# A change to a kernel

A Trainium2 kernel in raw Bass. Each change is traced through the code before it is run; then its result is given, and at the end why.

## The inputs

From the reference program:

~~~python
kernel_name = 'mk_xattn_seq_d1_seqx_r4_95ed9b'
~~~

The reference program's inputs, by name, type and shape:

~~~text
x: float32 [4, 512, 512]
ctx_2048: float32 [4, 512, 512]
mask_BxS2_bf1: bool [4, 512]
L0_xattn_ln1_w: float32 [512]
L0_xattn_ln1_b: float32 [512]
L0_xattn_q_w: float32 [512, 512]
L0_xattn_q_b: float32 [512]
L0_xattn_k_w: float32 [512, 512]
L0_xattn_k_b: float32 [512]
L0_xattn_v_w: float32 [512, 512]
L0_xattn_v_b: float32 [512]
L0_xattn_cproj_w: float32 [512, 512]
L0_xattn_cproj_b: float32 [512]
L0_xattn_ln2_w: float32 [512]
L0_xattn_ln2_b: float32 [512]
L0_xattn_fc_w: float32 [512, 2048]
L0_xattn_fc_b: float32 [2048]
L0_xattn_proj_w: float32 [2048, 512]
L0_xattn_proj_b: float32 [512]
~~~

## The kernel

This version passes the check below. Parts that the changes do not touch are left out, as marked.

~~~python
import concourse.bass as bass
from concourse import mybir
from contextlib import ExitStack
def cross_attention_block(nc: bass.Bass, x, ctxT, mask, vecs, q_w, k_w, v_w, c_w, c_b, fc_w, pj_w, pj_b, out):
    F32 = mybir.dt.float32
    R = mybir.dt.float32r
    U8 = mybir.dt.uint8
    ALU = mybir.AluOpType
    ACT = mybir.ActivationFunctionType
    AX = mybir.AxisListType
    B = 4
    SCALE = 1.0 / float(32 ** 0.5)
    EPS = 1e-5
    NS = 16
    NF = 16
    NI = 4 * NS
    NJ = B * NF
    ctx = ExitStack()
    with ctx:
        def sb(name, shape, dt):
            return ctx.enter_context(nc.sbuf_tensor(name, shape, dt))
        BIG = sb("BIG", [128, 24576], R)
        with nc.sbuf_tensor("WK", [128, 8192], R) as WK:
            pass
        with nc.sbuf_tensor("Pt", [128, 6, 2, 512], F32) as Pt, nc.sbuf_tensor("HN", [128, 4, 512], F32) as HN:
            pass
        SLX = sb("SLX", [128, 8192], R)
# ... lines 28 to 35 stand in the diff
        R0 = sb("R0", [128, 4, 512], F32)
        R1 = sb("R1", [128, 4, 512], F32)
        R2 = sb("R2", [128, 4, 512], F32)
        FU = sb("FU", [128, 2, 512], F32)
# ... lines 40 to 43 left out
        vec = cols[:, 0:28].rearrange("p (v k) -> p v k", k=4)
# ... lines 45 to 50 left out
        mx = sb("mx", [128, 2, 16], F32)
        rc = sb("rc", [128, 16], F32)
        mT = sb("mT", [16, 128], R)
        def part(base, off, k):
            return base[:, off:off + 2048].rearrange("p (k n) -> p k n", k=k)
        WV = [part(BIG, i * 2048, 4) for i in range(2)]
        WKQ = [part(WK, i * 2048, 4) for i in range(4)]
        CT = [[part(BIG, 4096 + (2 * i + s) * 2048, 4) for s in range(2)] for i in range(2)]
        XT = [[part(BIG, 12288 + (2 * i + s) * 2048, 4) for s in range(2)] for i in range(2)]
        QK = [BIG[:, 20480 + i * 1024:20480 + (i + 1) * 1024].rearrange("p (s n) -> p s n", s=2) for i in range(4)]
        WC = [part(BIG, 20480 + i * 2048, 4) for i in range(2)]
        STK = [[part(BIG, 4096 * i + s * 2048, 4) for s in range(2)] for i in (1, 3, 2)]
        AT = [part(BIG, 16384 + s * 2048, 4) for s in range(2)]
        YT = [YT0, YT1]
        LN = [HN, R0, R0, R0]
# ... lines 66 to 71 left out
        def bank(i):
            return ps[i // 2][:, i % 2, :]
        qs = nc.dram_tensor("qs", (NS, 2, 4, 32, 512), F32, kind="Internal").ap()
        ks = nc.dram_tensor("ks", (NS, 2, 4, 32, 512), F32, kind="Internal").ap()
        hd = nc.dram_tensor("hd", (16, 128, 512), F32, kind="Internal").ap()
# ... lines 77 to 79 left out
        cv = ctxT.rearrange("b (k p) n -> b p k n", p=128)
# ... lines 81 to 84 left out
        RAW_X = [(3, 0), (2, 1), (0, 2), (2, 2)]
# ... lines 86 to 99 stand in the diff
            for h in range(parts):
                S[f"d_raw{i}{h}"] = ctx.enter_context(nc.semaphore(f"s_d_raw{i}{h}"))
        class Lane:
# ... lines 103 to 105 left out
            def wait_ge(self, name, n):
# ... lines 107 to 152 stand in the diff
            if hp and m >= 27:
                return "v_ac", m - 26
            return "g_ac", 2 * m + hp + 1 if m < 27 else m + 28
# ... lines 156 to 164 left out
        def _(eng):
# ... lines 166 to 170 left out
            def store_qk(b, g, which):
                kq = 8 * b + g + (4 if which else 0)
                n = kq % 4
                scr = (ks, qs)[which]
                for h, done in ((0, "a_qh"), (1, "v_ql")):
                    sp.wait_ge(done, kq + 1)
                    eng.dma_start(scr[4 * b + g, h].rearrange("j d t -> (j d) t"),
                                  QK[n][:, h, :].bitcast(F32)).then_inc(S[f"d_qk{n}"], 16)
            def load_stack(s):
                n = s % 3
# ... lines 181 to 187 stand in the diff
                else:
                    sp.wait_ge("p_ra", last_s2(s - 3))
                sp.wait_ge(f"d_qk{s % 4}", 32 * (2 * (s // 4) + 2))
                sp.wait_ge("d_mk", 16)
# ... lines 192 to 196 left out
                    "o (a t) -> o a t", a=1).broadcast_to([1, 4, 512])).then_inc(sem, 16)
# ... lines 198 to 203 stand in the diff
                    sp.wait_ge("p_pv", 48)
                else:
                    sp.wait_ge(*lows(f - 2))
                eng.dma_start(RW[:, n, 0:512].rearrange("p (k n) -> p k n", k=4),
                              kp(fc_w)[:, :, f * 128:(f + 1) * 128]).then_inc(S[f"d_w{n}"], 16)
# ... lines 209 to 215 stand in the diff
                    sp.wait_ge("p_ym", 4 * (b - 1))
                for c in range(4):
                    sp.wait_ge(f"d_hd{c}", 16 * (b + 1))
                    eng.dma_start(LN[b][:, c, :], hd[4 * b + c]).then_inc(S[f"d_h{c}"], 16)
# ... lines 220 to 234 left out
            sp.wait_ge("v_lo", 9)
            sp.wait_ge("g_lo", 1)
            load_raw(2, xv[1], 2)
# ... lines 238 to 243 stand in the diff
                    load_stack(0)
                if b == 0:
                    sp.wait_ge("p_tr", 4)
                    load_raw(3, cv[2], 2)
# ... lines 248 to 263 left out
            for i in range(NI):
                s, kc = divmod(i, 4)
                b = i // 16
                if kc == 0 and s >= 1 and s + 2 < NS:
                    load_stack(s + 2)
                for m in range(4):
# ... lines 270 to 287 stand in the diff
                    load_slab(1)
                if i in SLABS:
                    load_slab(SLABS.index(i) + 2)
            sp.wait_ge("g_xc", 16)
            eng.dma_start(cbt[:, :], pj_b.partition_broadcast(128)).then_inc(S["d_pb"], 16)
            load_slab(6)
            for i in range(NJ + 1):
                b, f = divmod(i, NF)
                if i >= 1 and f == 0:
                    for c in range(4):
                        sp.wait_ge("v_o", 4 * (b - 1) + c + 1)
# ... lines 299 to 305 stand in the diff
                if i == 9:
# ... lines 307 to 320 left out
        def _(eng):
            pe = Lane(eng)
            def mm3(outp, a, b, first, last):
# ... lines 324 to 350 stand in the diff
                    if which:
                        pe.wait_ge("v_hi", 5)
                        if h:
                            pe.wait_ge("a_hi", 7)
# ... lines 355 to 357 left out
                    else:
                        pe.wait_ge("a_hi", 5 + h)
                        if h:
# ... lines 361 to 373 stand in the diff
                pe.wait_ge("cst", 2)
                pe.wait_ge("v_nm", 4 * (b + 1))
                for k in range(4):
                    if b:
                        pe.wait_ge("v_fu", 4 * (b - 1) + k + 1)
                    for c in range(4):
# ... lines 380 to 416 stand in the diff
                s, kc = divmod(i, 4)
                b, g = divmod(s, 4)
                pe.wait_ge("a_ra", RA[("s2", i, 3)] + 1)
                pe.wait_ge("a_v", 4 * (b + 1))
                if kc == 0:
# ... lines 422 to 432 stand in the diff
                i = 4 * s + kc
                pe.wait_ge("cst", 3)
                pe.wait_ge(*added(i, 0))
                pe.wait_ge(*added(i, 1))
                if kc == 1:
# ... lines 438 to 444 stand in the diff
            def cproj(b, c, outp):
                pe.wait_ge("v_wc", 4)
                pe.wait_ge("a_ah", 4 * b + 4)
                pe.wait_ge("g_al", 4 * b + 4)
                for k in range(4):
                    ins = mm3(outp, [a[:, k, c * 128:(c + 1) * 128] for a in AT], [w[:, k, :] for w in WC], k == 0, k == 3)
                return ins
            def y_turn(b, k, bk):
                for c in range(4):
                    ins = eng.transpose(bk[:, c * 128:(c + 1) * 128], LN[b][:, c, k * 128:(k + 1) * 128], ident[:, :])
                return ins
            def fc(i):
# ... lines 457 to 466 left out
                for k in range(4):
                    ins = mm3(bank(4 + i % 2), [sl[h][:, k * 128:(k + 1) * 128] for h in range(2)],
                              [Y[:, h, k, :] for h in range(2)], k == 0, k == 3)
                ins.then_inc(S["p_fc"], 1)
            def pj(i):
# ... lines 472 to 474 left out
                for c in range(4):
                    if f == 0:
                        if b:
                            pe.wait_ge("v_o", 4 * (b - 1) + c + 1)
                        else:
                            pe.wait_ge("a_ra", NA)
# ... lines 481 to 504 stand in the diff
                    if b == 3 and g == 2:
                        turn_maxima(0)
                    proj_T(b, g, 1)
# ... lines 508 to 542 stand in the diff
                if i < NJ:
# ... lines 544 to 548 left out
                if 2 <= i < 6:
                    if i < 4:
# ... lines 551 to 563 stand in the diff
        @block.scalar
        def _(eng):
            act = Lane(eng)
# ... lines 567 to 573 stand in the diff
                                   ACT.Copy).then_inc(S["a_hi"], 1)
            def x_high(b):
                for k in range(4):
                    act.wait_ge("v_fu", 4 * b + k + 1)
# ... lines 578 to 607 stand in the diff
                act.wait_ge("v_at", s + 1)
# ... lines 609 to 618 stand in the diff
                if s:
                    act.wait_ge("v_at", s)
# ... lines 621 to 626 stand in the diff
                g = HN[:, n, :] if i < 12 else R1[:, n, :]
                act.wait_ge("p_fc", i + 1)
# ... lines 629 to 639 left out
            for h in range(2):
                act.wait_ge(f"d_raw2{h}", 16)
                eng.activation(WKQ[0][:, 2 * h:2 * h + 2, :], raw[2][:, 2 * h:2 * h + 2, :], ACT.Copy).then_inc(S["a_hi"], 1)
# ... lines 643 to 651 stand in the diff
                    qk_high(b, g, 0)
# ... lines 653 to 656 left out
                for g in range(4):
                    if b == 3 and g == 2:
                        copy_maxima(0)
# ... lines 660 to 669 stand in the diff
                    turn = MAXIMA[4 * i + m][1]
                    if turn is not None:
# ... lines 672 to 683 stand in the diff
                    act.wait_ge("d_wc", 16)
                    for n in range(4):
                        act.wait_ge(f"d_qk{n}", 256)
# ... lines 687 to 702 left out
        def _(eng):
            dve = Lane(eng)
            def statistics(src, slot, n, c):
                eng.bn_stats(st[:, c, :], src[:, c, :]).then_inc(S["v_bn"], 1)
# ... lines 707 to 712 left out
            def norm(src, slot, n, c):
                dve.wait_ge("g_rs", n + 1)
                eng.tensor_scalar(src[:, c, :], src[:, c, :], mv[:, slot, c, 0:1], rs[:, slot, c:c + 1],
                                  ALU.subtract, ALU.mult).then_inc(S["v_nm"], 1)
            def x_norm(b):
# ... lines 718 to 722 left out
                for c in range(4):
                    norm(raw[i], b % 2, b, c)
            def x_affine(b):
                dve.wait_ge("d_vec", 16)
# ... lines 727 to 733 stand in the diff
                        dve.wait_ge("g_xl", 4 * (b - 1) + k + 1)
                    eng.tensor_scalar(R2[:, k, :], bank(k), vec[:, 0, k:k + 1], vec[:, 1, k:k + 1],
# ... lines 736 to 756 stand in the diff
# ... lines 757 to 762 left out
            def divide_c(s):
# ... lines 764 to 767 left out
                eng.tensor_tensor(R1[:, 3, :], R1[:, 0, :], R1[:, 2, :], ALU.mult).then_inc(S["v_at"], 1)
            def split_slab(f):
                sl = slab(f)
# ... lines 771 to 777 stand in the diff
                    dve.wait_ge("p_ra", NA)
                else:
                    dve.wait_ge("p_pv", NI)
# ... lines 781 to 794 left out
                eng.tensor_copy(WV[0][:, h:h + 1, :], raw[0][:, h:h + 1, :]).then_inc(S["v_hi"], 1)
# ... lines 796 to 809 left out
            eng.tensor_scalar(mf, R2[0:4, 0, 0:128].bitcast(U8), 1.0, None, ALU.subtract).then_inc(S["v_mf"], 1)
            dve.wait_ge("v_mf", 1)
            eng.tensor_scalar(mf, mf, 2.0 ** 127, None, ALU.mult).then_inc(S["v_mf"], 1)
# ... lines 813 to 821 stand in the diff
                    if b == 0 and g == 2:
                        x_affine(0)
# ... lines 824 to 831 stand in the diff
                    qk_low(b, g, 1)
# ... lines 833 to 857 stand in the diff
                    r = (2 * i + 1) % 6
# ... lines 859 to 883 stand in the diff
            split_slab(5)
            for i in range(NJ + 1):
                b, f = divmod(i, NF)
# ... lines 887 to 910 left out
                    eng.tensor_tensor(R2[:, c, :], bank(6 + i % 2), R2[:, c, :], ALU.add).then_inc(S["v_cp"], 1)
# ... lines 912 to 930 left out
        def _(eng):
            pool = Lane(eng)
            def low(dst, src, high, name):
                eng.tensor_tensor(dst, src, high.bitcast(F32), ALU.subtract).then_inc(S[name], 1)
# ... lines 935 to 937 left out
                eng.tensor_tensor(rs[:, slot, :], ve[:, slot, :], mh[:, :], ALU.pow).then_inc(S["g_rs"], 1)
# ... lines 939 to 942 left out
            def ctx_low(b):
                i = RAW_C[b][0]
                for h in range(2):
# ... lines 946 to 951 stand in the diff
            def y_low(b, k):
                pool.wait_ge("a_xh", 16 + 4 * b + k + 1)
                low(YT[b % 2][:, 1, k, :], FU[:, k % 2, :], YT[b % 2][:, 0, k, :], "g_xl")
# ... lines 955 to 976 left out
            for b in (2, 3):
# ... lines 978 to 986 stand in the diff
                        pool.wait_ge("a_ra", RA[("s2", i, 2 * hp + 1)] + 1)
                        if i == 1:
                            pool.wait_ge("p_tr", 16)
                        else:
                            pool.wait_ge("p_sm", i // 2)
                        eng.tensor_tensor(R0[:, 2 * hp:2 * hp + 2, :], Pt[:, (r - 2) % 6, :, :], Pt[:, r, :, :],
# ... lines 993 to 1008 stand in the diff
            slab_low(5)
            for i in range(NJ):
                b, f = divmod(i, NF)
# ... lines 1012 to 1021 left out
                        eng.tensor_tensor(R2[:, c, :], R2[:, c, :], cbt[:, :], ALU.add).then_inc(S["g_hb"], 1)
# ... lines 1023 to 1030 left out
def kernel(**inputs):
# ... lines 1032 to 1043 left out
    for n, a in data.items():
        a = _np.ascontiguousarray(a)
        arrays[f"in_{n}"] = a
        args.append(nc.dram_tensor(f"in_{n}", a.shape, _mybir.dt.from_np(a.dtype), kind="ExternalInput").ap())
    args.append(nc.dram_tensor("out_0", (4, 512, 512), _mybir.dt.float32, kind="ExternalOutput").ap())
# ... lines 1049 to 1051 left out
~~~

## The check

Each version is built for the chip and then run in the instruction-level simulator with its race detector on. The run must end, and the outputs must be finite and agree with the reference within bounds. A version can fail by a data race, a semaphore race, a deadlock, NaN or inf, wrong values, a read of memory that it has not written, or a refusal by the build. The simulator fills memory that was never written with NaN and refuses most reads of bytes that still belong to an earlier tile.

## Change 1, to the kernel above

~~~diff
--- before.py
+++ after.py
@@ -28,8 +28,11 @@
         with nc.sbuf_tensor("RAWY", [128, 2, 4, 512], F32) as RAWY:
             pass
         YT0 = sb("YT0", [128, 2, 4, 512], R)
-        with nc.sbuf_tensor("V", [128, 16, 512], F32) as V:
-            pass
+        with nc.sbuf_tensor("V", [128, 2, 4, 512], F32) as V:
+            with nc.sbuf_tensor("CF", [128, 2, 4, 512], F32) as CF:
+                pass
+            with nc.sbuf_tensor("CV", [128, 2, 4, 512], R) as CV:
+                pass
         RW = sb("RW", [128, 2, 1024], F32)
         YT1 = sb("YT1", [128, 2, 4, 512], R)
         HR = sb("HR", [128, 2, 2, 512], R)
@@ -86,14 +89,14 @@
         RAW_C = [(1, 0), (1, 1), (3, 1), (1, 2)]
         S = {}
         for name in ("cst",
-                     "p_pj", "p_tr", "p_ra", "p_rb", "p_pv", "p_sm", "p_cp", "p_ym", "p_fc", "p_pr",
-                     "a_hi", "a_v", "a_qh", "a_xh", "a_ra", "a_pv", "a_ab", "a_ah", "a_wc", "a_g",
+                     "p_pj", "p_un", "p_tr", "p_ra", "p_rb", "p_pv", "p_sm", "p_cp", "p_ym", "p_fc", "p_pr",
+                     "a_hi", "a_cv", "a_v", "a_qh", "a_xh", "a_ra", "a_pv", "a_ab", "a_ah", "a_wc", "a_g",
                      "v_hi", "v_lo", "v_bn", "v_ag", "v_ve", "v_nm", "v_mf", "v_fu", "v_ql", "v_rb", "v_t1", "v_rc",
                      "v_t2", "v_at", "v_wc", "v_ac", "v_sh", "v_sl", "v_hh", "v_hl", "v_o", "v_cp",
-                     "g_rs", "g_lo", "g_xl", "g_ac", "g_al", "g_xc", "g_sl", "g_hb",
+                     "g_rs", "g_lo", "g_cv", "g_xl", "g_ac", "g_al", "g_xc", "g_sl", "g_hb",
                      "d_vec", "d_m8", "d_mk", "d_on", "d_cb", "d_pb", "d_wc", "d_m"):
             S[name] = ctx.enter_context(nc.semaphore("s_" + name))
-        for name, n in (("d_st", 3), ("d_qk", 4), ("d_xr", 4), ("d_hd", 4), ("d_h", 4), ("d_hb", 4), ("d_o", 4), ("d_w", 2)):
+        for name, n in (("d_st", 3), ("d_qk", 4), ("d_xr", 4), ("d_hd", 4), ("d_h", 4), ("d_hb", 4), ("d_o", 4), ("d_cv", 4), ("d_w", 2)):
             for i in range(n):
                 S[f"{name}{i}"] = ctx.enter_context(nc.semaphore(f"s_{name}{i}"))
         for i, parts in enumerate((4, 4, 2, 2)):
@@ -107,46 +110,73 @@
                 if self.met.get(name, 0) < n:
                     self.eng.wait_ge(S[name], n)
                     self.met[name] = n
-        def evicted(u):
-            b, n = divmod(u, 12)
+        def product_no(b, n):
+            return n if b == 0 else 8 * b + n
+        def made(b, n):
+            return "p_pj", product_no(b, n) + 1
+        def evicted(b, n):
             return ("a_v", 4 * b + n + 1) if n < 4 else ("v_ql", 8 * b + n - 3)
-        def proj_bank(u):
-            return 4 + (u + 1) % 4 if u < 44 else 6 + (u + 1) % 2
+        BESIDE = {}
+        for b in range(3):
+            for c in range(4):
+                BESIDE[16 * b + (2, 10, 11, 12)[c]] = ("v", b + 1, c)
+                BESIDE[16 * (b + 1) + (4, 6, 8, 9)[c]] = ("c", b, c)
+        UNITS = [BESIDE[i] for i in range(NI) if i in BESIDE]
+        YT_STEPS = (43, 45, 47, 49)
+        def ready(u):
+            return "p_un", UNITS.index(u) + 1
+        def left(u):
+            kind, b, c = u
+            return ("a_v" if kind == "v" else "v_cp", 4 * b + c + 1)
         def plan_maxima():
             rows, done, due = [], 24, []
-            for s in range(NS):
-                for kc in range(4):
-                    for _ in range(4):
-                        tile = None
-                        if done < 16 * NS and (done < 16 * (s + 2) or kc >= 2):
-                            tile = done
-                            done += 1
-                        due = [(q, n - 1) for q, n in due]
-                        turn = None
-                        if due and due[0][1] == 0:
-                            turn = due.pop(0)[0]
-                        if tile is not None and tile % 16 == 15:
-                            due.append((tile // 16, 4))
-                        rows.append((tile, turn))
+            for _ in range(4 * NI):
+                tile = done if done < 16 * NS else None
+                done += 1
+                due = [(q, n - 1) for q, n in due]
+                turn = due.pop(0)[0] if due and due[0][1] == 0 else None
+                if tile is not None and tile % 16 == 15:
+                    due.append((tile // 16, 4))
+                rows.append((tile, turn))
             return rows
         MAXIMA = plan_maxima()
-        def plan_rings():
-            a, b = {("mt", 0): 0}, {("s1", n): n for n in range(24)}
+        def plan_psum():
+            place, last, a, b = {}, {}, {}, {}
+            def put(key, bk, release):
+                place[key] = (bk, last.get(bk))
+                last[bk] = release
+            def ring_a(key, late):
+                put(key, (3, 4, 5)[len(a) % 3] if late else 3 + len(a) % 2, ("a_ra", len(a) + 1))
+                a[key] = len(a)
+            def ring_b(key):
+                put(key, len(b) % 3, ("v_rb", len(b) + 1))
+                b[key] = len(b)
+            for bt in range(B):
+                for n in range(0 if bt == 0 else 4, 12):
+                    u = product_no(bt, n)
+                    put((bt, n), 4 + (u + 1) % 4 if u < 32 else 6 + (u + 1) % 2, evicted(bt, n))
+            for k in range(4):
+                last[k] = ("v_fu", 12 + k + 1)
+            for n in range(24):
+                ring_b(("s1", n))
+            ring_a(("mt", 0), False)
+            place["pv"], place["sm"] = last[6], last[7]
             for i in range(NI):
+                late = i >= 58
+                if i in BESIDE:
+                    put(BESIDE[i], 5, left(BESIDE[i]))
                 for j in range(4):
-                    a[("s2", i, j)] = len(a)
-                    for m in ((), (0, 1), (2,), (3,))[j]:
-                        tile, turn = MAXIMA[4 * i + m]
-                        if tile is not None:
-                            b[("s1", tile)] = len(b)
-                        if turn is not None:
-                            a[("mt", turn)] = len(a)
-                    if j == 2 and i >= 20 and 5 <= i % 16 < 9:
-                        b[("cp", i // 16 - 1, i % 16 - 5)] = len(b)
-                if i in (40, 44, 48, 52):
-                    b[("yt", (i - 40) // 4)] = len(b)
-            return a, b
-        RA, RB = plan_rings()
+                    ring_a(("s2", i, j), late)
+                for m in range(4):
+                    tile, turn = MAXIMA[4 * i + m]
+                    if m == 3 and i in YT_STEPS:
+                        ring_b(("yt", YT_STEPS.index(i)))
+                    if tile is not None:
+                        ring_b(("s1", tile))
+                    if turn is not None:
+                        ring_a(("mt", turn), late)
+            return place, a, b
+        PSUM, RA, RB = plan_psum()
         NA, NB = len(RA), len(RB)
         def added(i, hp):
             m = i // 2
@@ -181,7 +211,7 @@
                 sem = S[f"d_st{n}"]
                 qd, kd = STK[n][0].bitcast(F32), STK[n][1].bitcast(F32)
                 if s < 3:
-                    sp.wait_ge("p_pj", (32, 36, 44)[s])
+                    sp.wait_ge(*made(*((2, 7), (2, 11), (3, 7))[s]))
                     sp.wait_ge("d_on", 16)
                     for row in (qd[96:97], kd[97:98]):
                         eng.dma_start(row, on.rearrange("(o a) t -> o a t", a=1).broadcast_to([1, 4, 512])).then_inc(sem, 16)
@@ -198,6 +228,11 @@
             def store_max(q):
                 sp.wait_ge("a_ra", RA[("mt", q)] + 1)
                 eng.dma_start(STK[q % 3][0].bitcast(F32)[97:98, :, :], mT[:, :].bitcast(F32)).then_inc(S["d_m"], 16)
+            def load_context(b):
+                if b > 1:
+                    sp.wait_ge(*ready(("v", b - 1, 3)))
+                for k in range(4):
+                    eng.dma_start(CF[:, 1, k, :], cv[b][:, k, :]).then_inc(S[f"d_cv{k}"], 16)
             def load_slab(f):
                 n = f % 2
                 if f < 2:
@@ -209,7 +244,7 @@
                 eng.dma_start(RW[:, n, 512:1024], pj_w[f * 128:(f + 1) * 128, :]).then_inc(S[f"d_w{n}"], 16)
             def ln2_load(b):
                 if b == 0:
-                    sp.wait_ge("p_pj", 48)
+                    sp.wait_ge(*made(3, 11))
                 elif b == 1:
                     sp.wait_ge("p_sm", 2 * NS)
                 else:
@@ -238,6 +273,7 @@
             for b in range(B):
                 if b == 3:
                     load_stack(1)
+                    load_context(1)
                 for g in range(4):
                     store_qk(b, g, 0)
                 if b == 2:
@@ -270,18 +306,20 @@
                     turn = MAXIMA[4 * i + m][1]
                     if turn is not None:
                         store_max(turn)
-                    if m == 2 and i >= 20 and 5 <= i % 16 < 9:
-                        c = i % 16 - 5
-                        sp.wait_ge("v_rb", RB[("cp", b - 1, c)] + 1)
-                        eng.dma_start(hd[4 * (b - 1) + c], R2[:, c, :]).then_inc(S[f"d_hd{c}"], 16)
-                if i % 16 == 8:
+                if i - 1 in BESIDE and BESIDE[i - 1][0] == "c":
+                    u = BESIDE[i - 1]
+                    sp.wait_ge(*left(u))
+                    eng.dma_start(hd[4 * u[1] + u[2]], R2[:, u[2], :]).then_inc(S[f"d_hd{u[2]}"], 16)
+                if i in (13, 29):
+                    load_context(b + 2)
+                if i % 16 == 11:
                     for c in range(4):
                         if b == 0:
                             sp.wait_ge("v_wc", c + 1)
                         else:
                             sp.wait_ge(f"d_hd{c}", 16 * b)
                         eng.dma_start(R2[:, c, :], xv[b][:, c, :]).then_inc(S[f"d_xr{c}"], 16)
-                if i == 24:
+                if i == 28:
                     ln2_load(0)
                 if i == 48:
                     load_slab(0)
@@ -299,7 +337,7 @@
                         eng.dma_start(ov[4 * (b - 1) + c], R2[:, c, :]).then_inc(S[f"d_o{c}"], 16)
                 if 2 <= i < 6:
                     c = i - 2
-                    sp.wait_ge("v_cp", c + 1)
+                    sp.wait_ge("v_cp", 12 + c + 1)
                     eng.dma_start(hd[12 + c], R2[:, c, :]).then_inc(S[f"d_hd{c}"], 16)
                 if 1 <= i < 9:
                     load_slab(i + 6)
@@ -324,27 +362,37 @@
                 eng.matmul(outp, a[0], b[0], start=first, stop=False)
                 eng.matmul(outp, a[1], b[0], start=False, stop=False)
                 return eng.matmul(outp, a[0], b[1], start=False, stop=last)
-            def proj_V(b, cs):
-                for h in range(4 if b == 0 else 2):
-                    m = 1 if b == 0 else 2
-                    if b == 0:
-                        pe.wait_ge("v_hi", h + 1)
-                        pe.wait_ge("a_hi", h + 1)
-                        pe.wait_ge("v_lo", 2 * h + 2)
-                    else:
-                        pe.wait_ge("a_hi", 6 + 2 * b + h)
-                        pe.wait_ge("g_lo", 2 + 2 * b + h)
-                    for c in cs:
-                        u = 12 * b + c
-                        if h == 0 and u >= 4:
-                            pe.wait_ge(*evicted(u - 4))
-                        for k in range(m * h, m * h + m):
-                            ins = mm3(bank(proj_bank(u)), [a[:, k, c * 128:(c + 1) * 128] for a in CT[b % 2]],
-                                      [w[:, k, :] for w in WV], k == 0, k == 3)
-                        if k == 3:
+            def psum(key):
+                bk, before = PSUM[key]
+                if before:
+                    pe.wait_ge(*before)
+                return bank(bk)
+            def first_V():
+                for h in range(4):
+                    pe.wait_ge("v_hi", h + 1)
+                    pe.wait_ge("a_hi", h + 1)
+                    pe.wait_ge("v_lo", 2 * h + 2)
+                    for c in range(4):
+                        ins = mm3(psum((0, c)), [a[:, h, c * 128:(c + 1) * 128] for a in CT[0]],
+                                  [w[:, h, :] for w in WV], h == 0, h == 3)
+                        if h == 3:
                             ins.then_inc(S["p_pj"], 1)
+            def product(u, k):
+                kind, b, c = u
+                outp = psum(u) if k == 0 else bank(PSUM[u][0])
+                cols_c = slice(c * 128, (c + 1) * 128)
+                if kind == "v":
+                    pe.wait_ge("g_cv", 4 * b + k - 3)
+                    ins = mm3(outp, [CV[:, h, k, cols_c] for h in range(2)], [w[:, k, :] for w in WV], k == 0, k == 3)
+                else:
+                    pe.wait_ge("v_wc", k + 1)
+                    pe.wait_ge("a_ah", 4 * b + k + 1)
+                    pe.wait_ge("g_al", 4 * b + k + 1)
+                    ins = mm3(outp, [a[:, k, cols_c] for a in AT], [w[:, k, :] for w in WC], k == 0, k == 3)
+                if k == 3:
+                    ins.then_inc(S["p_un"], 1)
             def proj_T(b, g, which):
-                u = 12 * b + (8 if which else 4) + g
+                u = (b, (8 if which else 4) + g)
                 wt = WKQ[2 * which:2 * which + 2]
                 acts = XT[b % 2] if which else CT[b % 2]
                 for h in range(2):
@@ -361,13 +409,12 @@
                             pe.wait_ge("v_lo", 9)
                         else:
                             pe.wait_ge("g_lo", 1)
-                    if h == 0:
-                        if u >= 44:
-                            pe.wait_ge(*evicted((42, 41, 44, 45)[u - 44]))
-                        else:
-                            pe.wait_ge(*evicted(u - 4))
+                        if b:
+                            pe.wait_ge("a_hi", 6 + 2 * b + h)
+                            pe.wait_ge("g_lo", 2 + 2 * b + h)
+                    outp = psum(u)
                     for k in (2 * h, 2 * h + 1):
-                        ins = mm3(bank(proj_bank(u)), [w[:, k, g * 128:(g + 1) * 128] for w in wt],
+                        ins = mm3(outp, [w[:, k, g * 128:(g + 1) * 128] for w in wt],
                                   [a[:, k, :] for a in acts], k == 0, k == 3)
                 ins.then_inc(S["p_pj"], 1)
             def x_turn(b):
@@ -380,37 +427,25 @@
                         ins = eng.transpose(bank(k)[:, c * 128:(c + 1) * 128],
                                             raw[RAW_X[b][0]][:, c, k * 128:(k + 1) * 128], ident[:, :])
                     ins.then_inc(S["p_tr"], 1)
-            def ring_a(place):
-                if place >= 3:
-                    pe.wait_ge("a_ra", place - 2)
-                elif place:
-                    pe.wait_ge(*evicted(43))
-                return bank(3 + place % 3)
-            def ring_b(place):
-                if place >= 3:
-                    pe.wait_ge("v_rb", place - 2)
-                else:
-                    pe.wait_ge("v_fu", 13 + place)
-                return bank(place % 3)
             def s1(tile):
                 s, n = divmod(tile, 16)
                 qc, j = divmod(n, 4)
                 Q_, K_ = STK[s % 3]
                 pe.wait_ge(f"d_st{s % 3}", stacked(s))
-                bk = ring_b(RB[("s1", tile)])
+                bk = psum(("s1", tile))
                 eng.matmul(bk, Q_[0:97, j, qc * 128:(qc + 1) * 128], K_[0:97, j, :],
                            start=True, stop=True).then_inc(S["p_rb"], 1)
             def turn_maxima(q):
                 pe.wait_ge("cst", 2)
                 pe.wait_ge("v_rb", RB[("s1", 16 * q + 15)] + 1)
-                bk = ring_a(RA[("mt", q)])
+                bk = psum(("mt", q))
                 eng.transpose(bk[0:16, 0:128], mx[:, q % 2, :], ident[:, :]).then_inc(S["p_ra"], 1)
             def s2(i, j):
                 s, kc = divmod(i, 4)
                 Q_, K_ = STK[s % 3]
                 pe.wait_ge(f"d_st{s % 3}", stacked(s))
                 pe.wait_ge("d_m", 16 * (s + 1))
-                bk = ring_a(RA[("s2", i, j)])
+                bk = psum(("s2", i, j))
                 eng.matmul(bk, K_[0:98, j, kc * 128:(kc + 1) * 128], Q_[0:98, j, :],
                            start=True, stop=True).then_inc(S["p_ra"], 1)
             def pv(i):
@@ -422,11 +457,11 @@
                     if s:
                         pe.wait_ge("a_pv", s)
                     else:
-                        pe.wait_ge(*evicted(47))
+                        pe.wait_ge(*PSUM["pv"])
                 for j in range(4):
                     r = (2 * i + j // 2) % 6
                     c = (4 * g + j) * 32
-                    ins = eng.matmul(bank(6)[32 * j:32 * j + 32, :], V[:, 4 * b + kc, c:c + 32], Pt[:, r, j % 2, :],
+                    ins = eng.matmul(bank(6)[32 * j:32 * j + 32, :], V[:, b % 2, kc, c:c + 32], Pt[:, r, j % 2, :],
                                      start=kc == 0, stop=kc == 3)
                 ins.then_inc(S["p_pv"], 1)
             def sums(s, kc):
@@ -438,7 +473,7 @@
                     if s:
                         pe.wait_ge("v_t1", s)
                     else:
-                        pe.wait_ge(*evicted(46))
+                        pe.wait_ge(*PSUM["sm"])
                 for j in range(4):
                     ins = eng.matmul(bank(7)[32 * j:32 * j + 32, :], ones[:, :], R0[:, j, :], start=kc == 1, stop=kc == 3)
                 ins.then_inc(S["p_sm"], 1)
@@ -481,24 +516,15 @@
                             pe.wait_ge("v_rb", NB)
                     mm3(bank(c), [HR[:, i % 2, h, c * 128:(c + 1) * 128] for h in range(2)], [sl[2], sl[3]],
                         f == 0, f == NF - 1).then_inc(S["p_pr"], 1)
+            first_V()
             for b in range(B):
-                if b == 0:
-                    proj_V(0, range(4))
-                elif b < 3:
-                    proj_V(b, range(2))
-                    proj_V(b, range(2, 4))
-                else:
-                    for c in range(4):
-                        proj_V(b, [c])
-                        s1(2 * c)
-                        s1(2 * c + 1)
                 for g in range(4):
                     if b == 0 and g == 2:
                         x_turn(0)
                     proj_T(b, g, 0)
                     if b == 3:
-                        s1(8 + 2 * g)
-                        s1(9 + 2 * g)
+                        for n in range(3):
+                            s1(3 * g + n)
                 if 0 < b < 3:
                     x_turn(b + 1)
                 for g in range(4):
@@ -508,35 +534,36 @@
                     if b == 0 and g == 1:
                         x_turn(1)
                     if b == 3:
-                        s1(16 + 2 * g)
-                        s1(17 + 2 * g)
+                        for n in range(3):
+                            s1(12 + 3 * g + n)
             for i in range(NI):
                 s, kc = divmod(i, 4)
-                b = i // 16
+                u = BESIDE.get(i)
                 s2(i, 0)
                 s2(i, 1)
+                if u:
+                    product(u, 0)
                 for m in range(4):
-                    if m >= 2:
-                        s2(i, m)
+                    if m in (1, 2):
+                        s2(i, m + 1)
+                    if m == 3 and i in YT_STEPS:
+                        k = YT_STEPS.index(i)
+                        pe.wait_ge("v_nm", 20)
+                        y_turn(0, k, psum(("yt", k))).then_inc(S["p_rb"], 1)
                     tile, turn = MAXIMA[4 * i + m]
                     if tile is not None:
                         s1(tile)
                     if turn is not None:
                         turn_maxima(turn)
-                    if m == 2 and kc == 1 and i >= 5:
-                        sums(s - 1, 3)
-                    if m == 2 and i >= 20 and 5 <= i % 16 < 9:
-                        bk = ring_b(RB[("cp", b - 1, i % 16 - 5)])
-                        cproj(b - 1, i % 16 - 5, bk).then_inc(S["p_rb"], 1)
-                if kc == 3:
-                    sums(s, 1)
-                if i >= 1:
-                    pv(i - 1)
-                if i in (40, 44, 48, 52):
-                    k = (i - 40) // 4
-                    pe.wait_ge("v_nm", 20)
-                    bk = ring_b(RB[("yt", k)])
-                    y_turn(0, k, bk).then_inc(S["p_rb"], 1)
+                    if m == 0 and i:
+                        pv(i - 1)
+                    if m == 2:
+                        if kc == 3:
+                            sums(s, 1)
+                        if kc == 1 and s:
+                            sums(s - 1, 3)
+                    if u and m < 3:
+                        product(u, m + 1)
             pv(NI - 1)
             for i in range(NJ + 1):
                 b, f = divmod(i, NF)
@@ -551,13 +578,13 @@
                         pe.wait_ge("a_pv", NS)
                         pe.wait_ge("v_t1", NS)
                     else:
-                        pe.wait_ge("v_cp", i - 3)
+                        pe.wait_ge("v_cp", 12 + i - 3)
                     cproj(3, i - 2, bank(6 + i % 2)).then_inc(S["p_cp"], 1)
                 if i < NJ and b + 1 < B and 11 <= f < 15:
                     k = f - 11
                     pe.wait_ge("v_nm", 16 + 4 * (b + 1) + 4)
                     if b == 0 and k < 2:
-                        pe.wait_ge("v_cp", 4 - k)
+                        pe.wait_ge("v_cp", 12 + 4 - k)
                     else:
                         pe.wait_ge("v_fu", 16 + 4 * b + k - 1)
                     y_turn(b + 1, k, bank(6 + f % 2)).then_inc(S["p_ym"], 1)
@@ -567,7 +594,7 @@
             def split_ctx(b):
                 i, n = RAW_C[b]
                 if b >= 2:
-                    act.wait_ge("p_pj", 12 * (b - 2) + 8)
+                    act.wait_ge(*made(b - 2, 7))
                 for h in range(2):
                     act.wait_ge(f"d_raw{i}{h}", 16 * (n + 1))
                     eng.activation(CT[b % 2][0][:, 2 * h:2 * h + 2, :], raw[i][:, 2 * h:2 * h + 2, :],
@@ -578,30 +605,30 @@
                     eng.activation(XT[b % 2][0][:, k, :], R2[:, k, :], ACT.Copy).then_inc(S["a_xh"], 1)
             def qk_high(b, g, which):
                 kq = 8 * b + 4 * which + g
-                u = 12 * b + 4 + 4 * which + g
+                u = (b, 4 + 4 * which + g)
                 n = kq % 4
                 act.wait_ge("d_vec", 16)
-                act.wait_ge("p_pj", u + 1)
+                act.wait_ge(*made(*u))
                 if kq >= 4:
                     act.wait_ge(f"d_qk{n}", 32 * (kq // 4))
-                eng.activation(QK[n][:, 0, :], bank(proj_bank(u)), ACT.Identity,
+                eng.activation(QK[n][:, 0, :], bank(PSUM[u][0]), ACT.Identity,
                                bias=vec[:, 3 - which, g:g + 1]).then_inc(S["a_qh"], 1)
             def copy_maxima(q):
                 place = RA[("mt", q)]
                 act.wait_ge("p_ra", place + 1)
                 if q:
                     act.wait_ge("d_m", 16 * q)
-                eng.activation(mT[:, :], bank(3 + place % 3)[0:16, 0:128], ACT.Copy, scale=-1.0).then_inc(S["a_ra"], 1)
+                eng.activation(mT[:, :], bank(PSUM[("mt", q)][0])[0:16, 0:128], ACT.Copy, scale=-1.0).then_inc(S["a_ra"], 1)
             def exp(i, j):
                 r = (2 * i + j // 2) % 6
                 place = RA[("s2", i, j)]
                 act.wait_ge("p_ra", place + 1)
                 if i < 3:
-                    act.wait_ge("p_pj", 48)
+                    act.wait_ge(*made(3, 11))
                 else:
                     act.wait_ge("p_pv", i - 2)
                     act.wait_ge(*added(i - 3, j // 2))
-                eng.activation(Pt[:, r, j % 2, :], bank(3 + place % 3), ACT.Exp, scale=SCALE).then_inc(S["a_ra"], 1)
+                eng.activation(Pt[:, r, j % 2, :], bank(PSUM[("s2", i, j)][0]), ACT.Exp, scale=SCALE).then_inc(S["a_ra"], 1)
             def split_out(s):
                 b, g = divmod(s, 4)
                 ta = R1[:, 3, :]
@@ -609,10 +636,7 @@
                 eng.activation(ta, ta, ACT.Identity, bias=vec[:, 4, g:g + 1]).then_inc(S["a_ab"], 1)
                 act.wait_ge("a_ab", s + 1)
                 if g == 0:
-                    if b:
-                        act.wait_ge("p_rb", RB[("cp", b - 1, 3)] + 1)
-                    else:
-                        act.wait_ge("p_pj", 48)
+                    act.wait_ge(*(ready(("c", b - 1, 3)) if b else made(3, 11)))
                 eng.activation(AT[0][:, g, :], ta, ACT.Copy).then_inc(S["a_ah"], 1)
             def copy_pv(s):
                 act.wait_ge("p_pv", 4 * s + 4)
@@ -621,6 +645,15 @@
                 else:
                     act.wait_ge("g_lo", 7)
                 eng.activation(R1[:, 0, :], bank(6), ACT.Copy).then_inc(S["a_pv"], 1)
+            def copy_v(u):
+                kind, b, c = u
+                act.wait_ge(*ready(u))
+                if b >= 2:
+                    act.wait_ge("p_pv", 16 * (b - 1))
+                eng.activation(V[:, b % 2, c, :], bank(PSUM[u][0]), ACT.Copy).then_inc(S["a_v"], 1)
+            def context_high(b, k):
+                act.wait_ge(f"d_cv{k}", 16 * b)
+                eng.activation(CV[:, 0, k, :], CF[:, 1, k, :], ACT.Copy).then_inc(S["a_cv"], 1)
             def gelu(i):
                 b, f = divmod(i, NF)
                 n = i % 2
@@ -643,9 +676,9 @@
             act.wait_ge("d_raw01", 32)
             eng.activation(WKQ[2][:, 2:4, :], raw[0][:, 2:4, :], ACT.Copy).then_inc(S["a_hi"], 1)
             for b in range(B):
-                for c in range(4):
-                    act.wait_ge("p_pj", 12 * b + c + 1)
-                    eng.activation(V[:, 4 * b + c, :], bank(proj_bank(12 * b + c)), ACT.Copy).then_inc(S["a_v"], 1)
+                for c in range(4 if b == 0 else 0):
+                    act.wait_ge(*made(0, c))
+                    eng.activation(V[:, 0, c, :], bank(PSUM[(0, c)][0]), ACT.Copy).then_inc(S["a_v"], 1)
                 for g in range(4):
                     if b == 0 and g == 2:
                         x_high(0)
@@ -660,10 +693,16 @@
                     qk_high(b, g, 1)
                     if b == 0 and g == 1:
                         x_high(1)
+            for k in range(4):
+                context_high(1, k)
             for i in range(NI):
                 s, kc = divmod(i, 4)
                 exp(i, 0)
                 exp(i, 1)
+                if i - 1 in BESIDE and BESIDE[i - 1][0] == "v":
+                    copy_v(BESIDE[i - 1])
+                if kc == 0 and s:
+                    copy_pv(s - 1)
                 for m in range(4):
                     if m >= 2:
                         exp(i, m)
@@ -672,12 +711,13 @@
                         copy_maxima(turn)
                 if i >= 5 and kc == 3 and (s - 1) % 4:
                     split_out(s - 1)
-                if i >= 5 and kc == 0 and (s - 2) % 4 == 0:
+                if i >= 5 and kc == 2 and (s - 2) % 4 == 0:
                     split_out(s - 2)
-                if i >= 1 and (i - 1) % 4 == 3:
-                    copy_pv((i - 1) // 4)
-                if i in (40, 44, 48, 52):
-                    k = (i - 40) // 4
+                if i in (14, 15, 30, 31):
+                    for k in (0, 1) if i % 2 == 0 else (2, 3):
+                        context_high(i // 16 + 2, k)
+                if i in YT_STEPS:
+                    k = YT_STEPS.index(i)
                     act.wait_ge("v_rb", RB[("yt", k)] + 1)
                     eng.activation(YT0[:, 0, k, :], FU[:, k % 2, :], ACT.Copy).then_inc(S["a_xh"], 1)
                 if 1 <= i <= 4:
@@ -727,7 +767,7 @@
                 if b == 0:
                     dve.wait_ge("d_mk", 16)
                 if b >= 2:
-                    dve.wait_ge("p_pj", 12 * (b - 2) + 12)
+                    dve.wait_ge(*made(b - 2, 11))
                 for k in range(4):
                     dve.wait_ge("p_tr", 4 * b + k + 1)
                     if b:
@@ -736,21 +776,25 @@
                                       ALU.mult, ALU.add).then_inc(S["v_fu"], 1)
             def qk_low(b, g, which):
                 kq = 8 * b + 4 * which + g
-                u = 12 * b + 4 + 4 * which + g
+                u = (b, 4 + 4 * which + g)
                 dve.wait_ge("d_vec", 16)
                 dve.wait_ge("a_qh", kq + 1)
                 eng.scalar_tensor_tensor(
-                    out=QK[kq % 4][:, 1, :], in0=bank(proj_bank(u)), scalar=vec[:, 3 - which, g:g + 1],
+                    out=QK[kq % 4][:, 1, :], in0=bank(PSUM[u][0]), scalar=vec[:, 3 - which, g:g + 1],
                     in1=QK[kq % 4][:, 0, :].bitcast(F32), op0=ALU.add, op1=ALU.subtract).then_inc(S["v_ql"], 1)
             def maximum(tile):
                 s, n = divmod(tile, 16)
                 qc, j = divmod(n, 4)
-                place = RB[("s1", tile)]
-                dve.wait_ge("p_rb", place + 1)
+                dve.wait_ge("p_rb", RB[("s1", tile)] + 1)
                 if s >= 2:
                     dve.wait_ge("p_ra", RA[("mt", s - 2)] + 1)
-                eng.tensor_reduce(mx[:, s % 2, 4 * j + qc:4 * j + qc + 1], bank(place % 3),
+                eng.tensor_reduce(mx[:, s % 2, 4 * j + qc:4 * j + qc + 1], bank(PSUM[("s1", tile)][0]),
                                   AX.X, ALU.max).then_inc(S["v_rb"], 1)
+            def residual(u):
+                kind, b, c = u
+                dve.wait_ge(*ready(u))
+                dve.wait_ge("g_xc", 4 * b + c + 1)
+                eng.tensor_tensor(R2[:, c, :], bank(PSUM[u][0]), R2[:, c, :], ALU.add).then_inc(S["v_cp"], 1)
             def divide_a(s):
                 dve.wait_ge("p_sm", 2 * s + 2)
                 eng.transpose(R1[:, 1, :], bank(7)).then_inc(S["v_t1"], 1)
@@ -771,7 +815,7 @@
                 n = f % 2
                 dve.wait_ge(f"d_w{n}", 32 * (f // 2 + 1))
                 if f < 2:
-                    dve.wait_ge("p_pj", 48)
+                    dve.wait_ge(*ready(("v", 3, 3)))
                 elif f < 4:
                     dve.wait_ge("p_ra", last_s2(13))
                 elif f < 6:
@@ -813,9 +857,6 @@
             dve.wait_ge("d_raw00", 32)
             eng.tensor_copy(WKQ[2][:, 0:2, :], raw[0][:, 0:2, :]).then_inc(S["v_hi"], 1)
             for b in range(B):
-                if b == 3:
-                    for tile in range(8):
-                        maximum(tile)
                 if 0 < b < 3:
                     x_norm(b + 1)
                 for g in range(4):
@@ -824,8 +865,8 @@
                         x_norm(1)
                     qk_low(b, g, 0)
                     if b == 3:
-                        maximum(8 + 2 * g)
-                        maximum(9 + 2 * g)
+                        for n in range(3):
+                            maximum(3 * g + n)
                 if 0 < b < 3:
                     x_affine(b + 1)
                 for g in range(4):
@@ -833,25 +874,28 @@
                     if b == 0 and g == 1:
                         x_affine(1)
                     if b == 3:
-                        maximum(16 + 2 * g)
-                        maximum(17 + 2 * g)
+                        for n in range(3):
+                            maximum(12 + 3 * g + n)
             for i in range(NI):
                 s, kc = divmod(i, 4)
                 b = i // 16
                 for m in range(4):
                     tile = MAXIMA[4 * i + m][0]
+                    if m == 3 and i in YT_STEPS:
+                        k = YT_STEPS.index(i)
+                        dve.wait_ge("p_rb", RB[("yt", k)] + 1)
+                        if k >= 2:
+                            dve.wait_ge("g_xl", 16 + k - 1)
+                        eng.tensor_scalar(FU[:, k % 2, :], bank(PSUM[("yt", k)][0]), vec[:, 5, k:k + 1], vec[:, 6, k:k + 1],
+                                          ALU.mult, ALU.add).then_inc(S["v_rb"], 1)
                     if tile is not None:
                         maximum(tile)
+                    if m == 0 and i - 1 in BESIDE and BESIDE[i - 1][0] == "c":
+                        residual(BESIDE[i - 1])
                     if m == 1 and i >= 5 and kc == 2:
                         divide_a(s - 1)
                     if m == 1 and i >= 5 and kc == 3:
                         divide_c(s - 1)
-                    if m == 2 and i >= 20 and 5 <= i % 16 < 9:
-                        c = i % 16 - 5
-                        place = RB[("cp", b - 1, c)]
-                        dve.wait_ge("p_rb", place + 1)
-                        dve.wait_ge("g_xc", 4 * (b - 1) + c + 1)
-                        eng.tensor_tensor(R2[:, c, :], bank(place % 3), R2[:, c, :], ALU.add).then_inc(S["v_rb"], 1)
                 if i >= 5 and kc == 2:
                     divide_b(s - 1)
                 if i >= 54 and kc % 2:
@@ -859,25 +903,17 @@
                     dve.wait_ge("a_ra", RA[("s2", i, 3)] + 1)
                     dve.wait_ge("p_sm", i // 2)
                     eng.tensor_tensor(R0[:, 2:4, :], Pt[:, (r - 2) % 6, :, :], Pt[:, r, :, :], ALU.add).then_inc(S["v_ac"], 1)
-                if i in (40, 44, 48, 52):
-                    k = (i - 40) // 4
-                    place = RB[("yt", k)]
-                    dve.wait_ge("p_rb", place + 1)
-                    if k >= 2:
-                        dve.wait_ge("g_xl", 16 + k - 1)
-                    eng.tensor_scalar(FU[:, k % 2, :], bank(place % 3), vec[:, 5, k:k + 1], vec[:, 6, k:k + 1],
-                                      ALU.mult, ALU.add).then_inc(S["v_rb"], 1)
                 if 1 <= i <= 4:
                     dve.wait_ge("a_wc", i)
                     eng.tensor_tensor(WC[1][:, i - 1, :], R2[:, i - 1, :], WC[0][:, i - 1, :].bitcast(F32),
                                       ALU.subtract).then_inc(S["v_wc"], 1)
-                if 26 <= i < 30:
-                    dve.wait_ge(f"d_h{i - 26}", 16)
-                    statistics(HN, 0, 4, i - 26)
-                if i == 30:
+                if 30 <= i < 34:
+                    dve.wait_ge(f"d_h{i - 30}", 16)
+                    statistics(HN, 0, 4, i - 30)
+                if i == 34:
                     variances(0, 4)
-                if 31 <= i < 39 and i % 2:
-                    norm(HN, 0, 4, (i - 31) // 2)
+                if i in (36, 38, 40, 42):
+                    norm(HN, 0, 4, (i - 36) // 2)
                 if i in SLABS:
                     split_slab(SLABS.index(i))
             split_slab(4)
@@ -946,6 +982,9 @@
                     pool.wait_ge("a_hi", 6 + 2 * b + h)
                     low(CT[b % 2][1][:, 2 * h:2 * h + 2, :], raw[i][:, 2 * h:2 * h + 2, :],
                         CT[b % 2][0][:, 2 * h:2 * h + 2, :], "g_lo")
+            def context_low(b, k):
+                pool.wait_ge("a_cv", 4 * b + k - 3)
+                low(CV[:, 1, k, :], CF[:, 1, k, :], CV[:, 0, k, :], "g_cv")
             def out_low(s):
                 pool.wait_ge("a_ah", s + 1)
                 low(AT[1][:, s % 4, :], R1[:, 3, :], AT[0][:, s % 4, :], "g_al")
@@ -978,9 +1017,14 @@
                 root(b % 2, b)
                 ctx_low(b)
                 x_low(b)
+            for k in range(4):
+                context_low(1, k)
             for i in range(NI):
                 s, kc = divmod(i, 4)
                 b = i // 16
+                if i in (15, 31):
+                    context_low(b + 2, 0)
+                    context_low(b + 2, 1)
                 if kc % 2:
                     for hp in range(2 if i < 54 else 1):
                         r = (2 * i + hp) % 6
@@ -993,16 +1037,19 @@
                                           ALU.add).then_inc(S["g_ac"], 1)
                 if i >= 5 and kc == 3 and (s - 1) % 4:
                     out_low(s - 1)
-                if i >= 5 and kc == 0 and (s - 2) % 4 == 0:
+                if i >= 5 and kc == 2 and (s - 2) % 4 == 0:
                     out_low(s - 2)
-                if i in (40, 44, 48, 52):
-                    y_low(0, (i - 40) // 4)
-                if 10 <= i % 16 < 14:
-                    c = i % 16 - 10
+                if i in (16, 32):
+                    context_low(b + 1, 2)
+                    context_low(b + 1, 3)
+                if i in YT_STEPS:
+                    y_low(0, YT_STEPS.index(i))
+                if 12 <= i % 16:
+                    c = i % 16 - 12
                     pool.wait_ge("d_cb", 16)
                     pool.wait_ge(f"d_xr{c}", 16 * (b + 1))
                     eng.tensor_tensor(R2[:, c, :], R2[:, c, :], cbt[:, :], ALU.add).then_inc(S["g_xc"], 1)
-                if i == 30:
+                if i == 34:
                     root(0, 4)
                 if i in SLABS[:2]:
                     slab_low(SLABS.index(i))
~~~

### Trace

1. Hunks in the diff's order.
- SBUF: `V` shrinks to two batch slots, with `CF` and then `CV` above it.
- Semaphores `p_un`, `a_cv`, `g_cv` and `d_cv0..3` are added.
- Plans: `product_no`, `made`, `evicted`, `BESIDE`, `UNITS`, `ready`, `left`, a simpler `plan_maxima`, and `plan_psum` (ring b on banks 0-2, ring a on banks 3-4 and later 3-5, units on bank 5).
- SP: `load_stack` waits, `load_context`, the `ln2_load` wait, `hd` stores and the `xr` load steps.
- PE: `psum`, `first_V`, `product`, `proj_T` waits, `s1`/`s2`/turns through the plan, `V[:, b % 2, ...]`, and a reordered main loop.
- ACT: `copy_v`, `context_high`, and moved `copy_pv` and `split_out`.
- DVE: `residual`, tile order in batch 3, moved YT and statistics steps.
- Pool: `context_low` and moved steps.

2. SBUF bytes. Old `V` is 16*512*4 = 32768 bytes. New `V` is 16384, and `CF` and `CV` each take the next 16384 in turn. `RW` (8 KiB), `YT1` (16 KiB) and `HR` (8 KiB) then cover the same 32 KiB, so the peak is unchanged. `V[:,0]` lies under `RW`, `V[:,1]` under `YT1[:,0]`, and `CF[:,1]` and `CV[:,1]` under `HR`.

3. Does the alias of `CF[:,1]` with `CV[:,1]` hurt? `context_high(1,0)` waits `d_cv0` >= 16, reads `CF[:,1,0]` and writes `CV[:,0,0]`. `context_low(1,0)` waits `a_cv` >= 1, then subtracts in place. `product` waits `g_cv` >= 4*1+0-3 = 1. The next `load_context(2)` waits `ready(("v", 1, 3))`, after the last read. That closes it.

4. V slots. Batch 2 goes into slot 0 behind `act.wait_ge("p_pv", 16 * (b - 1))` = 16, so the batch 0 reads are over; batch 3 goes into slot 1 behind 32. `pv` waits `a_v` >= 4*(b+1), and the batch 1 copies stand at ACT steps 3, 11, 12 and 13, before `pv(16)`. `load_slab` for the first slabs keeps `p_pv` 48. Closed.

5. `p_pj` counts. Batch 0 gives products 0..11, batch 1 gives 12..19, batch 3 gives 28..35. `made(2,7)` = 24 is the last use of `CT[0]`, `made(2,11)` = 28 the last of `XT[0]`, and `made(3,7)` = 32 the last of `CT[1]`. These match the stacks' bytes. Total increments are 4 + 32 = 36 = `made(3,11)`.

6. Projection banks. Product 32 takes bank 7 after product 30; 33 takes bank 6 after 29; 34 takes bank 7 after 32; 35 takes bank 6 after 33. `PSUM["pv"]` is the eviction of product 35 and `PSUM["sm"]` that of 34. Bank 5's last projection is 28 and bank 4's is 31. Each is recorded in `last`. Closed.

7. Ring a order. The plan puts the turn after all four `s2`. A tile with number 16q+15 stands at row 7 mod 16, and its turn four rows later, at row 11 mod 16, so i % 4 == 2 and m == 3. PE issues `s2(i,3)` at m == 2 and ACT copies the maxima after `exp(i,3)`. The orders agree. The first turn needs `v_rb` >= 16, and before g == 2 of batch 3 tiles 0..17 have been issued. Closed.

8. Unit steps. Sorted, `BESIDE` has 2, 10, 11, 12, 18, 20, 22, 24, 25, 26, 27, 28, 34 and so on, without collision. Every unit takes bank 5, and `put` gives it the `left` of the unit before. Can each wait be met when units stand at neighbouring steps?

9. Value units first, i = 11. PE issues `s2(11,0)`, `s2(11,1)`, then `product(("v",1,2),0)`, which waits `a_v` for `("v",1,1)`. ACT at i = 11 runs `exp(11,0)`, `exp(11,1)`, then `copy_v(BESIDE[10])`. Both exps need only `s2` matmuls that precede the product. No cycle.

10. i = 20: the earlier unit is `("v",2,0)` of step 18, copied at ACT step 19, so it is free. i = 22 and i = 24: the residuals of units 20 and 22 stand at DVE steps 21 and 23, where PE has no unit ahead of the tiles. Free.

11. i = 25, unit `("c",0,3)`. `PSUM[u]` is (5, `left(("c",0,2))`) = (5, (`"v_cp"`, 3)), because unit `("c",0,2)` stands at step 24. PE order is `s2(25,0)`, `s2(25,1)`, then `if u: product(u, 0)`, whose `psum(u)` waits `v_cp` >= 3. Only afterwards comes `for m in range(4)` with `s1(tile)`.

12. Who raises `v_cp` to 3? `residual(("c",0,2))`, at DVE i = 25, m == 0. The lines there are `if tile is not None: maximum(tile)` and then `if m == 0 and i - 1 in BESIDE ...: residual(BESIDE[i - 1])`. The tile at row 4*25+0 = 100 is 24+100 = 124, below 256, so it exists.

13. `maximum(124)` waits `p_rb` >= `RB[("s1",124)] + 1`. No `yt` entry precedes step 43, so RB is 124 and the wait is for 125. Through i = 24, m = 3, PE has issued tiles 0..123, giving `p_rb` = 124. Tile 124 is issued in PE's m == 0 of step 25, behind the blocked `product`.

14. Could another increment free either side? `p_rb` rises only at `s1` and `yt` transposes, all PE instructions behind the wait. The other `v_cp` increment stands in the DVE loop over NJ, after this loop. `Lane.wait_ge` skips only values already met on that engine; neither 3 nor 125 has been met. The engine queues run in program order, so DVE cannot take the residual ahead of the maximum.

15. Could the stop come from something earlier? `g_xc` for c = 2 is raised by Pool at step 14, after the SP load at step 11, and is not in the cycle. `AT` for the product has `a_ah` 1..4 from `split_out(0..3)`, at ACT steps 10, 11, 15 and 19. `split_out(4)` stands at ACT step 26 behind `ready(("c",0,3))`, after unit 25. The moved `copy_pv` at kc == 0 waits for `pv(i-1)`, issued at PE's m == 0 with no need of later ACT work. The wait lines inside `copy_pv` and `divide_c` are partly left out, and nothing printed shows a race there.

16. Weighing. The bytes, slots and counts close. The cycle at step 25 is certain on every schedule: PE waits for `v_cp` 3 ahead of `s1(124)`, and DVE waits for `s1(124)` ahead of the residual that gives `v_cp` 3. The same shape recurs at i = 26 for `v_cp` 4, and at 41 and 42. The forecast is a hang in the main loop at i = 25.

Verdict before the run: it deadlocks (chance of passing: 3 in 100).

### Result

The version deadlocked.

~~~text
DeadlockException: Deadlock detected!
simulate(): machine quiescent with 44 timeline(s) still parked — deadlock:
  core 0 I-1993: parked on SemWait { wait: SyncWait { sync_type: semaphore, id: 144, ant_name: Some("s_v_cp"), wait_mode: sem_ge_imm, wait_value: Some(3), wait_reg: None }, receive_overhead_ns: 29 }
  core 0 I-347: parked on SemWait { wait: SyncWait { sync_type: semaphore, id: 144, ant_name: Some("s_v_cp"), wait_mode: sem_ge_imm, wait_value: Some(3), wait_reg: None }, receive_overhead_ns: 0 }
  core 0 I-5457: parked on SemWait { wait: SyncWait { sync_type: semaphore, id: 104, ant_name: Some("s_p_ra"), wait_mode: sem_ge_imm, wait_value: Some
~~~

## Trying a fix

Steps 11 to 14 found it: both `s_v_cp` parks, I-1993 and I-347, want 3, the count step 12 assigns to `residual(("c",0,2))`. The `s_p_ra` line is cut. `residual` must precede `maximum` at m == 0, which also mends steps 26, 41, 42 and 57.

~~~diff
--- before.py
+++ after.py
@@ -889,8 +889,8 @@
                         eng.tensor_scalar(FU[:, k % 2, :], bank(PSUM[("yt", k)][0]), vec[:, 5, k:k + 1], vec[:, 6, k:k + 1],
                                           ALU.mult, ALU.add).then_inc(S["v_rb"], 1)
+                    if m == 0 and i - 1 in BESIDE and BESIDE[i - 1][0] == "c":
+                        residual(BESIDE[i - 1])
                     if tile is not None:
                         maximum(tile)
-                    if m == 0 and i - 1 in BESIDE and BESIDE[i - 1][0] == "c":
-                        residual(BESIDE[i - 1])
                     if m == 1 and i >= 5 and kc == 2:
                         divide_a(s - 1)
~~~

At step 25 `residual` now needs only `p_un` from the product finished in PE step 24 and `g_xc` from Pool step 14, so `v_cp` reaches 3 without `s1(124)`. The order of `v_rb` increments and all totals stay as they were. The `s2` matmuls that first take bank 5 from step 58 gain the same freedom. What remains is a race or a second stop in the moved `copy_pv`, `divide_c` or slab work, parts of which are left out. Chance of passing: 86 in 100.

The patched version passed the check.

The run confirms that the reordered program ends and matches the reference; it was not run on a chip. The patch cures the fault by swapping two operations of one engine: `maximum` now follows the residual, whose product PE issued before `s1(tile)`. "must precede" is too strong: starting the product behind `s1(tile)` would also break the cycle. "gain the same freedom" is false: step 58 has no tile, so no `maximum` stood ahead there. `copy_pv` is printed whole.

## Why change 1 failed

The deciding rule is from the code: an in-order stream must not wait for an increment that depends on that stream's later instruction. The Trainium skill states that VectorE is strict FIFO and that MATMULs keep program order. Before the change `cproj` took a place in ring b, whose wait reached three places back, and DVE emptied that ring in PE's order. A chip would hang too (not run).

The trace in hindsight. The forecast was right, and by the real cause; steps 11 to 13 decided it. The printed part of the message shows the wait for `v_cp` 3 but no wait for `p_rb`, so that half of the cycle comes from the code. One statement in step 15 is false. It says that waits inside `copy_pv` are partly left out, but all of them are printed: `p_pv` >= 4*s + 4, then `v_at` >= s or, for s = 0, `g_lo` >= 7. Step 9 is incomplete: `exp(11,j)` also waits for `p_pv` >= 9 and for `added(8, ...)`, which depend on PE work ahead of the product, so its conclusion holds. The failing run stopped before the recurrences in step 16, which leaves out i = 57, with tile 252 and `v_cp` 11. Some lines of `divide_c` are left out; the patched version keeps `divide_c` and the moved `copy_pv` where they are, and its run shows no checker fault there. No second fault showed.

To carry over. When consecutive uses share one buffer, such as a PSUM bank, check that the release of the first does not stand, on its in-order engine, behind an operation fed by instructions the producer issues only after its wait for the second use. Uses at adjacent steps are the first place to look.
